# A change to a kernel

A Trainium2 kernel in raw Bass. Each change is traced through the code before it is run; then its result is given, and at the end why.

## The inputs

From the reference program:

~~~python
kernel_name = 'mk_flamingo_gated_d2_seqx_r8_74ca0c'
~~~

The reference program's inputs, by name, type and shape:

~~~text
x: float32 [128, 64, 128]
ctx_1024: float32 [128, 64, 128]
g_xattn: float32 [2]
g_ffn: float32 [2]
L0_xattn_Wq: float32 [128, 128]
L0_xattn_bq: float32 [128]
L0_xattn_Wk: float32 [128, 128]
L0_xattn_bk: float32 [128]
L0_xattn_Wv: float32 [128, 128]
L0_xattn_bv: float32 [128]
L0_xattn_Wo: float32 [128, 128]
L0_xattn_bo: float32 [128]
L0_ffn_W1: float32 [8, 128, 512]
L0_ffn_b1: float32 [8, 512]
L0_ffn_W2: float32 [8, 512, 128]
L0_ffn_b2: float32 [8, 128]
L1_xattn_W_vk: float32 [128, 128]
L1_xattn_b_vk: float32 [128]
L1_xattn_W_lk: float32 [128, 128]
L1_xattn_b_lk: float32 [128]
L1_xattn_W_vv: float32 [128, 128]
L1_xattn_b_vv: float32 [128]
L1_xattn_W_lv: float32 [128, 128]
L1_xattn_b_lv: float32 [128]
L1_ffn_gate_w: float32 [8, 128]
L1_ffn_gate_bias: float32 [8]
L1_ffn_w1: float32 [8, 128, 128]
L1_ffn_w3: float32 [8, 128, 128]
L1_ffn_w2: float32 [8, 128, 128]
L1_ffn_sw1: float32 [256, 128]
L1_ffn_sw3: float32 [256, 128]
L1_ffn_sw2: float32 [128, 256]
~~~

## The kernel

This version passes the check below. Parts that the changes do not touch are left out, as marked.

~~~python
from contextlib import ExitStack
import concourse.bass as bass
from concourse import mybir
F32 = mybir.dt.float32
F32R = mybir.dt.float32r
I32 = mybir.dt.int32
ALU = mybir.AluOpType
ACT = mybir.ActivationFunctionType
X = mybir.AxisListType.X
P = 128
D = 128
TILES = 4
CH = TILES * P
SEQ = 64
HEADS, HD = 16, 8
HH = HEADS * HEADS
E0, FJ = 8, 4
E1, SHARED = 8, 2
UNITS = SHARED + E1
# ... lines 20 to 25 stand in the diff
BROWS = BG + 8
CBVK, CBLK = 0, 1
# ... lines 28 to 30 left out
KMAX = 2 * max(BLOCKS)
GT = KMAX + 1
NT = [2 * s + 7 for s in BLOCKS]
# ... lines 34 to 51 left out
TICKS = C0[-1] + 18
CROSS = C0[0] - 4
# ... lines 54 to 60 stand in the diff
    return [(c, tick - C0[c]) for c in range(NC) if -4 <= tick - C0[c] < 8]
def d_parts(tick):
    return [(c, tick - C0[c] - 8) for c in range(NC) if 0 <= tick - C0[c] - 8 <= 8]
def has(c):
    return 0 <= c < NC
# ... lines 66 to 69 left out
        self.sem, self.per = sem, per
    def at(self, c, k=None):
        return c * self.per + (self.per if k is None else k)
# ... lines 73 to 120 left out
def build(nc, x, ctx_in, g_x, g_f, w_small, w1, w2, w13, w2u, bias_rows, bias_cols, bias2, out):
# ... lines 122 to 126 left out
    with ExitStack() as stack:
        def sb(name, shape, dt=F32):
            return stack.enter_context(nc.sbuf_tensor(name, shape, dt))
# ... lines 130 to 133 left out
        def signal(name, per=1):
            return Signal(sem(name), per)
        ws = sb("ws", [P, WSMALL])
# ... lines 137 to 139 left out
        brow, bcol = sb("brow", [P, BROWS]), sb("bcol", [P, 2])
        gates_raw, tg, tgh = sb("gates_raw", [P, 4]), sb("tg", [P, 4]), sb("tgh", [P, 1])
        ident, upper, ones = sb("ident", [P, P]), sb("upper", [P, P]), sb("ones", [P, P])
# ... lines 143 to 145 left out
        full_i, full = sb("full_i", [P, E0, KMAX], I32), sb("full", [P, E0, KMAX])
        tile_i, tile_f = sb("tile_i", [1, max(NT)], I32), sb("tile_f", [1, max(NT)])
# ... lines 148 to 161 stand in the diff
        hge = sb("hge", [P, TILES, TRUNC_MAX])
        heq = sb("heq", [P, TILES, E0, MOD_K])
# ... lines 164 to 182 left out
        hid = [sb(f"hid{i}", [P, FJ, RT]) for i in range(2)]
        x2s = [sb(f"x2s{i}", [P, 2, D]) for i in range(2)]
# ... lines 185 to 192 stand in the diff
        x3 = sb("x3", [P, TILES, D])
        xn3 = sb("xn3", [P, TILES, D])
# ... lines 195 to 204 left out
        raw = [hu[:, i, :] for i in range(2)]
        M = [bank("MA"), bank("MC")]
        ZB, YB = [bank("ZB0"), bank("ZB1")], bank("YB")
        ZD, YD = [bank("ZD0"), bank("ZD1")], bank("YD")
        small = YD
        unit_pair, unit_sums = [ZD, ZB], [YD, YB]
        def sm(name, i=0, n=None):
            at = SM[name].start + i
            return small[:, at:at + (SM[name].stop - SM[name].start if n is None else n)]
# ... lines 214 to 219 stand in the diff
        s_pool, s_act0, s_dve0 = sem("s_pool_consts"), sem("s_act_consts"), sem("s_dve_consts")
        PIECES = E0 + 5
        ld_raw = [signal(f"ld_raw{i}", 16) for i in range(2)]
        raw_hi, raw_lo = signal("raw_hi", 2), signal("raw_lo")
        st_w1 = [signal(f"st_w1_{i}", 16) for i in range(4)]
        m_full, m_free = [sem("ma_full"), sem("mc_full")], [sem("ma_free"), sem("mc_free")]
        ln_stats = [signal(f"ln_stats{k}", 3) for k in range(4)]
        ln_pair, ln_rstd = signal("ln_pair", 2), {k: signal(f"ln_rstd{k}", 2) for k in (2, 3)}
# ... lines 228 to 234 stand in the diff
        run_s = signal("run_start")
        slot_s = signal("slots_ready", 2)
        st_xs = [[signal(f"st_xs{i}_{j}", 16) for j in range(TILES)] for i in range(2)]
        tab_s, home_s = signal("table_ready", 13), signal("homes_ready", 4 + max(BLOCKS))
        st_zero, st_pad = signal("st_zero", 16 * len(BLOCKS)), signal("st_pad", 16 * E0)
        ld_xb = [signal(f"ld_xb{i}", 16) for i in range(3)]
        ld_w1 = [signal(f"ld_w1_{i}", 16) for i in range(2)]
        ld_w2 = [signal(f"ld_w2_{i}", 32) for i in range(2)]
        pe_bt, bt_hi_s, bt_lo_s = signal("pe_bt"), signal("bt_hi_ready"), signal("bt_lo_ready")
        pe_z, relu_s = signal("pe_z", FJ), signal("relu_ready", FJ)
        pe_y, x2_s = signal("pe_y"), signal("x2_ready")
        st_x2 = [signal(f"st_x2_{i}", 16) for i in range(2)]
        ld_x2 = [signal(f"ld_x2_{j}", 16) for j in range(TILES)]
# ... lines 248 to 256 left out
        def filled(eng, name, c):
            i, n = USE[name, c]
            eng.wait_ge(m_full[i], n)
            return M[i]
        def emptied(eng, name, c):
            i, n = USE[name, c]
            eng.wait_ge(m_free[i], n)
        def free_of(name, c):
            return m_free[USE[name, c][0]]
        CONV0 = 9
        def conv_piece(i):
            if i < E0:
                b = w1b[(i // 2) % 2]
# ... lines 270 to 276 stand in the diff
                b, i = TBLOCK[t], t - TILE0[TBLOCK[t]]
                if i == 0:
# ... lines 279 to 307 left out
            def pads(b):
                sp.wait_ge(tab_s.sem, tab_s.at(b))
                for g in range(E0):
                    v = sp.value_load(tab_pad[b][0:1, g:g + 1], min_val=0, max_val=ROWS - RT)
                    sp.dma_start(xs[b][bass.ds(v, RT)].rearrange("(k p) d -> p k d", p=P),
                                 zrow[:].unsqueeze(1).broadcast_to([P, 2, 2 * D])).then_inc(st_pad.sem, 16)
# ... lines 314 to 316 left out
            sp.dma_start(ctx_t[:], ctx_in[:, 0:CH]).then_inc(ld_ca.sem, 16)
            sp.dma_start(ws[:], w_small).then_inc(s_ws, 16)
            sp.dma_start(brow[:], bias_rows.partition_broadcast(P)).then_inc(s_rows, 16)
            sp.dma_start(bcol[:], bias_cols).then_inc(s_cols, 16)
            sp.dma_start(w2u_sb[:, :, :].rearrange("p a n -> p (a n)"), w2u).then_inc(s_w2u, 16)
            sp.wait_ge(s_pool, POOL_CONSTS)
            for b in range(len(BLOCKS)):
                sp.dma_start(xs[b][8 * GT * RT:ROWS].rearrange("(k p) d -> p k d", p=P),
                             zrow[:].unsqueeze(1).broadcast_to([P, 14, 2 * D])).then_inc(st_zero.sem, 16)
            for tick in range(TICKS):
                s, k = a_part(tick)
                p, a, r = s + 1, s, s - 1
                if k == 4 and has(p + 1):
                    filled(sp, "kv1", p)
                    sp.dma_start(ctx_t[:], ctx_in[:, (p + 1) * CH:(p + 2) * CH]).then_inc(ld_ca.sem, 16)
# ... lines 332 to 340 left out
                if 0 <= i < PIECES:
                    if i >= 2:
                        sp.wait_ge(raw_lo.sem, raw_lo.at(i - 2))
                    sp.dma_start(raw[i % 2], conv_piece(i)[0]).then_inc(ld_raw[i % 2].sem, 16)
                if 0 <= i - 2 < E0:
                    e = i - 2
                    sp.wait_ge(raw_lo.sem, raw_lo.at(e))
                    part = w1b[(e // 2) % 2][:, e % 2, :].bitcast(F32)
                    sp.dma_start(w1s[e], part).then_inc(st_w1[e % 4].sem, 16)
                    if e == 0:
                        sp.dma_start(w1s[E0], part).then_inc(st_w1[e % 4].sem, 16)
# ... lines 352 to 374 left out
                    if t + 2 < NTILES and TBLOCK[t + 2] == TBLOCK[t]:
                        load_w1(t + 2)
# ... lines 377 to 383 stand in the diff
                        sp.wait_ge(xd_s.sem, xd_s.at(d))
                        sp.dma_start(out_v[d], xd[:]).then_inc(st_out.sem, 16)
            sp.wait_ge(st_out.sem, st_out.at(NC - 1))
        @block.gpsimd
        def _(pool):
            def consts():
                pool.memset(ident[:], 0.0).then_inc(s_pool, 1)
                pool.memset(before[:], 1.0).then_inc(s_pool, 1)
                pool.memset(upper[:], 1.0).then_inc(s_pool, 1)
                pool.memset(ones[:], 1.0).then_inc(s_pool, 1)
                pool.memset(upto[:], 1.0).then_inc(s_pool, 1)
                pool.memset(below[:], float(RT)).then_inc(s_pool, 1)
                pool.memset(neghalf[:], -0.5).then_inc(s_pool, 1)
                pool.memset(blockdiag[:, 0:2, :], 0.0).then_inc(s_pool, 1)
                pool.memset(blockdiag[:, 2:4, :], 0.0).then_inc(s_pool, 1)
                pool.memset(zrow[:], 0.0).then_inc(s_pool, 1)
                pool.wait_ge(s_pool, 10)
                pool.affine_select(out=ident[:], in_=ident[:], compare_op=ALU.not_equal, fill=1.0, base=0,
                                   pattern=[[-1, P]], channel_multiplier=1).then_inc(s_pool, 1)
                pool.affine_select(out=before[:], in_=before[:], compare_op=ALU.is_ge, fill=0.0, base=-1,
                                   pattern=[[1, E1], [-1, E1]], channel_multiplier=0).then_inc(s_pool, 1)
                pool.affine_select(out=upper[:], in_=upper[:], compare_op=ALU.is_ge, fill=0.0, base=-1,
                                   pattern=[[1, P]], channel_multiplier=-1).then_inc(s_pool, 1)
                pool.affine_select(out=upto[:], in_=upto[:], compare_op=ALU.is_ge, fill=0.0, base=0,
                                   pattern=[[1, E0], [-1, E0]], channel_multiplier=0).then_inc(s_pool, 1)
                pool.affine_select(out=below[:], in_=below[:], compare_op=ALU.is_ge, fill=0.0, base=-1,
                                   pattern=[[1, E0], [-1, E0]], channel_multiplier=0).then_inc(s_pool, 1)
                pool.iota(thr_i[:], pattern=[[1, TRUNC_MAX]], base=1, channel_multiplier=0).then_inc(s_pool, 1)
                pool.iota(mod_i[:], pattern=[[1, E0], [E0, MOD_K]], base=-2 * E0, channel_multiplier=0).then_inc(s_pool, 1)
                pool.iota(base_i[:], pattern=[[GT * RT // P, E0]], base=0, channel_multiplier=0).then_inc(s_pool, 1)
                pool.iota(full_i[:], pattern=[[GT * RT, E0], [RT, KMAX]], base=0, channel_multiplier=0).then_inc(s_pool, 1)
                pool.iota(tile_i[:], pattern=[[1, max(NT)]], base=0, channel_multiplier=0).then_inc(s_pool, 1)
                pool.memset(run_end[:], 0.0).then_inc(s_pool, 1)
                pool.memset(ve01[:], 1.0).then_inc(s_pool, 1)
                pool.memset(nmean01[:], 0.0).then_inc(s_pool, 1)
                pool.wait_ge(s_pool, POOL_CONSTS)
            def norm_pair(s):
# ... lines 421 to 432 left out
                pool.tensor_tensor(out=nmr01[:].rearrange("p a j -> p (a j)"), in0=nmean01[:].rearrange("p a j -> p (a j)"),
                                   in1=rstd01[:].rearrange("p a j -> p (a j)"), op=ALU.mult).then_inc(ln_pair.sem, 1)
            def norm(k, c):
# ... lines 436 to 438 left out
                pool.tensor_tensor(out=rstd23[:, k - 2, :], in0=ve23[:, k - 2, :], in1=neghalf[:, 0:TILES], op=ALU.pow).then_inc(ln_rstd[k].sem, 1)
                pool.wait_ge(ln_rstd[k].sem, ln_rstd[k].at(c, 1))
# ... lines 441 to 451 stand in the diff
                                   in0=q.unsqueeze(2).broadcast_to([P, HEADS, HEADS, HD]),
                                   in1=kk.unsqueeze(1).broadcast_to([P, HEADS, HEADS, HD]),
                                   op=ALU.mult).then_inc(pool_qk.sem, 1)
# ... lines 455 to 465 stand in the diff
            def scatter(r):
# ... lines 467 to 469 left out
                for j in range(TILES):
                    pool.indirect_dma_start(xs[b], bass.IndirectOffsetOnAxis(ap=slots[:, r, j:j + 1], axis=0),
                                            xrow[r % 2][:, j, :], None).then_inc(st_xs[r % 2][j].sem, 16)
            def gather(c, js):
                b = BLOCK_OF[c]
                last = TILE0[b] + NT[b] - 1
                for t in (last - 1, last):
                    pool.wait_ge(st_x2[t % 2].sem, st_x2[t % 2].at(t // 2))
                pool.wait_ge(home_s.sem, home_s.at(b))
                if has(c - 2):
                    emptied(pool, "att", c - 2)
                for j in js:
                    pool.indirect_dma_start(x2[c % 2][:, j, :], None, x2d[b],
                                            bass.IndirectOffsetOnAxis(ap=homes[:, c, j:j + 1], axis=0)).then_inc(ld_x2[j].sem, 16)
            consts()
            for tick in range(TICKS):
# ... lines 486 to 489 left out
                for c, kc in c_parts(tick):
                    if kc == -1:
                        norm(2, c)
# ... lines 493 to 503 stand in the diff
                        gather(c, (0, 1))
                    if kc == -3:
                        gather(c, (2, 3))
        @block.scalar
        def _(act):
            def weights():
                act.wait_ge(s_ws, 16)
# ... lines 511 to 516 stand in the diff
                elif k == 1:
                    act.wait_ge(ln_pair.sem, ln_pair.at(c + 2))
# ... lines 519 to 521 left out
                for j in range(TILES):
                    last = act.activation(dst(j), src(j), ACT.Identity, bias=nmr[:, j:j + 1], scale=rstd[:, j:j + 1])
                last.then_inc(ln_done[k].sem, 1)
# ... lines 525 to 530 stand in the diff
            def relus(n, js):
                t, e = n // 2, n % 2
# ... lines 533 to 535 left out
                act.wait_ge(pe_z.sem, pe_z.at(n, js[-1] + 1))
                for j in js:
                    act.activation(hid[n % 2][:, j, :], ZB[j // 2][:, (j % 2) * RT:(j % 2 + 1) * RT], ACT.Relu,
                                   bias=w2b[t % 2][:, e, FJ * D + j:FJ * D + j + 1]).then_inc(relu_s.sem, 1)
            def sorted_high(t):
                if ("bt", t) in USE:
                    filled(act, "bt", t)
# ... lines 543 to 547 left out
                act.activation(bt_hi[t % 2][:], b[:, 0:RT], ACT.Copy).then_inc(bt_hi_s.sem, 1)
            def exp_heads(a, pair):
                act.wait_ge(sub0.sem, sub0.at(a, 2 * pair + 2))
                sv = s0[:, 2 * pair:2 * pair + 2, :, :].rearrange("p t h e -> p (t h e)")
                act.activation(sv, sv, ACT.Exp, scale=HD ** -0.5).then_inc(exp0.sem, 1)
# ... lines 553 to 558 left out
            act.activation(tg[:], gates_raw[:], ACT.Tanh).then_inc(s_act0, 1)
            weights()
            act.wait_ge(s_cols, 16)
            for tick in range(TICKS):
# ... lines 563 to 570 left out
                    sorted_high(t)
                if k == 1 and has(r):
# ... lines 573 to 580 stand in the diff
                    if has(r):
                        row = xrow[r % 2]
                        normed(1, lambda j: row[:, j, D:2 * D], lambda j: row[:, j, 0:D], r)
                if k == 5:
                    if has(a):
# ... lines 586 to 591 stand in the diff
                    act.wait_ge(ld_raw[i % 2].sem, ld_raw[i % 2].at(i // 2))
                    if 4 <= i < E0:
                        act.wait_ge(st_w1[i % 4].sem, 32 if i % 4 == 0 else 16)
                    act.activation(hi, raw[i % 2], ACT.Copy).then_inc(raw_hi.sem, 1)
# ... lines 596 to 602 stand in the diff
                    if kc == 1:
                        with_bias(vk_t[:], "vk", c, CBVK)
                    if kc == 2:
# ... lines 606 to 608 left out
                        emptied(act, "sc", c)
                        act.activation(sc_sb[:], sc_sb[:], ACT.Exp, scale=D ** -0.5).then_inc(exp1.sem, 1)
                    if kc == 4:
                        plain(blockdiag_t[:, :, :].rearrange("p j n -> p (j n)"), "bdt", c)
# ... lines 613 to 618 left out
                for c, kc in c_parts(tick):
# ... lines 620 to 625 left out
                    if kc == 7:
# ... lines 627 to 632 left out
                        act.activation(ut_hi[:], b[:], ACT.Copy).then_inc(ut_hi_s.sem, 1)
# ... lines 634 to 639 left out
        def _(dve):
            def consts():
                def step(ins):
                    ins.then_inc(s_dve0, 1)
                dve.wait_ge(s_pool, POOL_CONSTS)
                step(dve.tensor_copy(thr[:], thr_i[:]))
                step(dve.tensor_copy(modv[:], mod_i[:]))
                step(dve.tensor_copy(base[:], base_i[:]))
                step(dve.tensor_copy(full[:], full_i[:]))
                step(dve.tensor_copy(tile_f[:], tile_i[:]))
                dve.wait_ge(s_act0, 1)
# ... lines 651 to 656 stand in the diff
                ve, nmean = (ve01[:, k, :], nmean01[:, k, :]) if k < 2 else (ve23[:, k - 2, :], nmean23[:, k - 2, :])
                mv = sm("mv", 8 * k, 8).rearrange("p (j n) -> p j n", j=TILES) if k < 2 else mv23[:, k - 2]
                for j in range(TILES):
                    last = dve.bn_stats(stats[:, k, j, :], src(j))
                last.then_inc(ln_stats[k].sem, 1)
                dve.wait_ge(ln_stats[k].sem, ln_stats[k].at(c, 1))
                for j in range(TILES):
                    last = dve.bn_aggr(mv[:, j, :], stats[:, k, j, :])
                last.then_inc(ln_stats[k].sem, 1)
# ... lines 666 to 672 left out
                dve.tensor_scalar(nmean, mv[:, :, 0], -1.0, None, ALU.mult)
                dve.tensor_scalar(ve, mv[:, :, 1], EPS, None, ALU.add).then_inc(ln_stats[k].sem, 1)
            def queries(p):
                b = filled(dve, "q", p)
                dve.tensor_tensor(out=q_sb[p % 2][:], in0=tiles(b), in1=brow[:, BQ:BQ + D].unsqueeze(1).broadcast_to([P, TILES, D]),
                                  op=ALU.add).then_inc(free_of("q", p), 1)
            def keys_values(p, half):
                b = filled(dve, f"kv{half}", p)
                dve.tensor_tensor(out=kv_sb[p % 2][:, 2 * half:2 * half + 2, :],
# ... lines 682 to 691 stand in the diff
                dve.tensor_reduce(out=mx0[:, ts, :], in_=s0[:, ts, :, :], axis=X, op=ALU.max).then_inc(sub0.sem, 1)
                dve.wait_ge(sub0.sem, sub0.at(a, 2 * pair + 1))
                sv = s0[:, ts, :, :].rearrange("p t h e -> p (t h) e")
                m = mx0[:, ts, :].rearrange("p t h -> p (t h)")
                dve.tensor_tensor(out=sv, in0=sv, in1=m.unsqueeze(2).broadcast_to([P, 2 * HEADS, HEADS]),
                                  op=ALU.subtract).then_inc(sub0.sem, 1)
            def head_sum(a, pair):
                ts = slice(2 * pair, 2 * pair + 2)
                dve.wait_ge(exp0.sem, exp0.at(a, pair + 1))
                dve.tensor_reduce(out=sum0[:, ts, :], in_=s0[:, ts, :, :], axis=X, op=ALU.add).then_inc(rec0_s.sem, 1)
# ... lines 702 to 709 stand in the diff
                dve.wait_ge(av_sum.sem, av_sum.at(a, 2 * pair + 2))
                dve.wait_ge(rec0_s.sem, rec0_s.at(a, 2 * pair + 2))
                o = o_sb[a % 2][:, ts, :].rearrange("p t (h d) -> p (t h) d", h=HEADS)
                rc = rec0[:, ts, :].rearrange("p t h -> p (t h)")
                dve.tensor_tensor(out=o, in0=o, in1=rc.unsqueeze(2).broadcast_to([P, 2 * HEADS, HD]),
                                  op=ALU.mult).then_inc(o_ready.sem, 1)
            def attended(r):
                dve.wait_ge(ld_xr[r % 2].sem, ld_xr[r % 2].at(r // 2))
                b = filled(dve, "wo", r)
                xv = xrow[r % 2][:, :, 0:D]
                dve.scalar_tensor_tensor(out=xv, in0=tiles(b), scalar=tg[:, 0:1], in1=xv, op0=ALU.mult, op1=ALU.add).then_inc(free_of("wo", r), 1)
            def pick_group(r):
# ... lines 722 to 728 left out
                dve.tensor_reduce(out=sm("hsum"), in_=row[:, :, D:D + 2], axis=X, op=ALU.add).then_inc(s, 1)
# ... lines 730 to 733 left out
                dve.scalar_tensor_tensor(out=hle, in0=hs, scalar=-1.0, in1=th_, op0=ALU.mult, op1=ALU.is_ge).then_inc(s, 1)
                dve.wait_ge(pick.sem, pick.at(r, 3))
                dve.tensor_tensor(out=hge[:], in0=hge[:], in1=hle, op=ALU.subtract).then_inc(s, 1)
                dve.wait_ge(pick.sem, pick.at(r, 4))
                dve.tensor_reduce(out=sm("htr"), in_=hge[:], axis=X, op=ALU.add).then_inc(s, 1)
                dve.wait_ge(pick.sem, pick.at(r, 5))
                dve.tensor_tensor(out=heq[:], in0=sm("htr").unsqueeze(2).unsqueeze(3).broadcast_to([P, TILES, E0, MOD_K]),
                                  in1=modv[:].unsqueeze(1).broadcast_to([P, TILES, E0, MOD_K]), op=ALU.is_equal).then_inc(s, 1)
                dve.wait_ge(pick.sem, pick.at(r, 6))
                dve.tensor_reduce(out=o[:, 0:TILES, :], in_=heq[:], axis=X, op=ALU.add).then_inc(s, 1)
                dve.wait_ge(pick.sem, pick.at(r, 7))
                total = o.rearrange("p j g -> p g j")
                if r in LAST:
                    if BLOCK_OF[r] > 0:
                        filled(dve, "totals", LAST[BLOCK_OF[r] - 1])
                    dve.tensor_reduce(out=run_end[:], in_=total, axis=X, op=ALU.add).then_inc(s, 1)
                else:
                    dve.tensor_reduce(out=oh[r + 1][:, TILES, :], in_=total, axis=X, op=ALU.add).then_inc(s, 1)
            def pick_slots(r):
                b = filled(dve, "rank", r)
                dve.tensor_tensor(out=spick[:], in0=b[:, 0:TILES * E0].rearrange("p (j g) -> p j g", j=TILES), in1=oh[r][:, 0:TILES, :],
                                  op=ALU.mult).then_inc(free_of("rank", r), 1)
                emptied(dve, "rank", r)
                dve.tensor_reduce(out=slot_f[:, r, :], in_=spick[:], axis=X, op=ALU.add).then_inc(slot_s.sem, 1)
                dve.wait_ge(slot_s.sem, slot_s.at(r, 1))
                dve.tensor_copy(slots[:, r, :], slot_f[:, r, :]).then_inc(slot_s.sem, 1)
            def table(r):
# ... lines 761 to 766 left out
                dve.tensor_tensor(out=t_cmp[:], in0=bank_[:, 0:E0].unsqueeze(2).broadcast_to([P, E0, KMAX]), in1=full[:], op=ALU.is_gt).then_inc(s, 1)
# ... lines 768 to 820 left out
            def biased(row, dst, *use):
                b = filled(dve, *use)
                dve.tensor_tensor(out=dst[:], in0=tiles(b), in1=brow[:, row:row + D].unsqueeze(1).broadcast_to([P, TILES, D]),
                                  op=ALU.add).then_inc(free_of(*use), 1)
# ... lines 825 to 847 left out
                dve.scalar_tensor_tensor(out=x3[:], in0=tiles(b), scalar=tg[:, 1:2], in1=x2[c % 2][:], op0=ALU.mult, op1=ALU.add).then_inc(free_of("att", c), 1)
# ... lines 849 to 859 left out
            def route_tokens(d):
# ... lines 861 to 882 left out
                dve.tensor_reduce(out=rank[:], in_=cmp_gt[:], axis=X, op=ALU.add).then_inc(r, 1)
                dve.wait_ge(route.sem, route.at(d, 10))
                dve.scalar_tensor_tensor(out=gate[:], in0=rank[:], scalar=2.0, in1=scg[:], op0=ALU.is_lt, op1=ALU.mult).then_inc(r, 1)
                dve.wait_ge(route.sem, route.at(d, 11))
            def unit_gated(d, u):
# ... lines 888 to 893 left out
                dve.tensor_tensor(out=hu[:, u % 2, :], in0=su[:, u % 2, :], in1=unit_pair[PAIR[d, u][0]][1][:], op=ALU.mult).then_inc(hu_s.sem, 1)
            def unit_sum(d, u):
                if u == 0:
                    return
                if u == 1:
# ... lines 899 to 901 left out
                    dve.scalar_tensor_tensor(out=xd[:], in0=tiles(unit_sums[SUM[d, u][0]]), scalar=tg[:, 3:4], in1=x3[:], op0=ALU.mult, op1=ALU.add).then_inc(xd_s.sem, 1)
# ... lines 903 to 906 left out
                for j in range(TILES):
                    last = dve.scalar_tensor_tensor(out=xd[:, j, :], in0=b[:, j * P:(j + 1) * P], scalar=gate[:, j, u - SHARED:u - SHARED + 1],
                                                    in1=xd[:, j, :], op0=ALU.mult, op1=ALU.add)
                last.then_inc(xd_s.sem, 1)
# ... lines 911 to 916 left out
            for tick in range(TICKS):
# ... lines 918 to 935 left out
                if k == 3:
                    if has(a):
                        head_scores(a, 2)
                    if has(r):
# ... lines 940 to 954 stand in the diff
                    if has(r):
                        pick_group(r)
                if k == 6:
                    if has(a):
# ... lines 959 to 966 stand in the diff
                    if has(r):
                        pick_slots(r)
# ... lines 969 to 971 left out
                i = tick - CONV0 - 1
# ... lines 973 to 979 stand in the diff
                    if kd == 0:
                        logits_max(d)
                for c, kc in c_parts(tick):
                    if kc == -2:
# ... lines 984 to 986 left out
                    if kc == 2:
                        biased(BVV, vv_sb, "vv", c)
                    if kc == 3:
# ... lines 990 to 995 left out
                    sorted_low(t)
# ... lines 997 to 1007 stand in the diff
                        dve.wait_ge(ut_hi_s.sem, ut_hi_s.at(c))
                        b = filled(dve, "xt3", c)
                        dve.tensor_tensor(out=ut_lo[:], in0=b[:], in1=ut_hi[:].bitcast(F32), op=ALU.subtract).then_inc(free_of("xt3", c), 1)
# ... lines 1011 to 1013 left out
        def _(pe):
# ... lines 1015 to 1022 left out
            def full(name, c):
                return m_full[USE[name, c][0]]
            def transposes(bank_, src):
                for j in range(TILES):
                    last = pe.transpose(bank_[:, j * P:(j + 1) * P], src[:, j, :], ident[:])
                return last
            def by_token(bank_, t, w, width, which=range(TILES), start=True):
                for n, j in enumerate(which):
                    last = pe.matmul(bank_[:, n * width:(n + 1) * width], t[:, j * P:(j + 1) * P], ws[:, w:w + width], start=start, stop=start or j == which[-1])
                return last
            def three(dst, l_hi, l_lo, r_hi, r_lo):
                pe.matmul(dst, l_hi, r_hi, start=True, stop=False)
                pe.matmul(dst, l_lo, r_hi, start=False, stop=False)
                return pe.matmul(dst, l_hi, r_lo, start=False, stop=True)
            def sorted_t(t):
                if ("bt", t) in USE:
# ... lines 1039 to 1046 stand in the diff
                for kk in range(2):
                    last = pe.transpose(b[:, kk * P:(kk + 1) * P], xb[t % 3][:, kk, D:2 * D], ident[:])
                last.then_inc(done, 1)
            def expert_in(n, js):
                t, e = n // 2, n % 2
                if ("bt", t) in USE:
                    emptied(pe, "bt", t)
# ... lines 1054 to 1056 left out
                if n > 0:
                    pe.wait_ge(relu_s.sem, relu_s.at(n - 1, js[-1] + 1))
# ... lines 1059 to 1062 left out
            def expert_out(n):
# ... lines 1064 to 1070 left out
                for kk in range(2):
                    for f in range(FJ):
                        last = pe.matmul(YB[:, kk * P:(kk + 1) * P], hid[n % 2][:, f, kk * P:(kk + 1) * P], w2b[t % 2][:, e, f * D:(f + 1) * D],
                                         start=False, stop=(e == 1 and kk == 1 and f == FJ - 1))
                last.then_inc(pe_y.sem, 1)
            def unit_in(d, u):
                pair, earlier = PAIR[d, u]
                for i, (old, done) in enumerate(((silu_s, pe_up), (hu_s, pe_gate))):
# ... lines 1079 to 1083 left out
                    three(unit_pair[pair][i][:], w13_hi[:, ns], w13_lo[:, ns], ut_hi[:], ut_lo[:]).then_inc(done.sem, 1)
            def unit_out(d, u):
# ... lines 1086 to 1096 left out
                for j in range(TILES):
                    js = slice(j * P, (j + 1) * P)
                    if u == 1:
                        for v in range(SHARED):
                            last = pe.matmul(b[:, js], hu[:, v, js], w2u_sb[:, v, :], start=(v == 0), stop=(v == SHARED - 1))
                    else:
                        last = pe.matmul(b[:, js], hu[:, u % 2, js], w2u_sb[:, u, :], start=True, stop=True)
                last.then_inc(pe_f.sem, 1)
            def unit_half(d, pos):
                if pos in UNIT_OUT:
# ... lines 1107 to 1112 stand in the diff
                    if name == "ot":
                        pe.wait_ge(o_ready.sem, o_ready.at(c))
# ... lines 1115 to 1132 stand in the diff
                        cols = TILES * E0
                        pe.matmul(b[:, 0:cols], upper[:], o[:, 0:TILES, :], start=True, stop=False)
                        pe.matmul(b[:, 0:cols], ones[:], o[:, TILES, :].unsqueeze(1).broadcast_to([P, TILES, E0]), start=False, stop=False)
                        for j in range(TILES - 1):
                            last = pe.matmul(b[:, (j + 1) * E0:cols], ones[:], o[:, j, :].unsqueeze(1).broadcast_to([P, TILES - 1 - j, E0]),
                                             start=False, stop=(j == TILES - 2))
                        last.then_inc(full(name, c), 1)
                    if name == "totals":
                        pe.matmul(b[:, 0:E0], ones[:], run_end[:], start=True, stop=True).then_inc(full(name, c), 1)
            def cross(name, c):
                b = fill(name, c)
                done = full(name, c)
                if name == "lg":
                    emptied(pe, "xt3", c)
                    for j in range(TILES):
                        js = slice(j * P, (j + 1) * P)
                        cols = slice(2 * j * E1, 2 * (j + 1) * E1)
                        pe.matmul(b[:, cols], ut_hi[:, js], wg_parts[:], start=True, stop=False)
                        last = pe.matmul(b[:, cols], ut_lo[:, js], wg_high[:], start=False, stop=True)
                    last.then_inc(done, 1)
                if name == "lk":
                    pe.wait_ge(ld_cc.sem, ld_cc.at(c))
                    pe.matmul(b[:], ws[:, WLK:WLK + P], ctx2_t[:], start=True, stop=True).then_inc(done, 1)
                if name == "xt2":
                    pe.wait_ge(ln_done[2].sem, ln_done[2].at(c))
                    transposes(b, xn2).then_inc(done, 1)
                if name == "vk":
                    emptied(pe, "xt2", c)
                    pe.matmul(b[:], ws[:, WVK:WVK + P], xt2[:], start=True, stop=True).then_inc(done, 1)
                if name == "sc":
                    emptied(pe, "vk", c)
                    emptied(pe, "lk", c)
                    for j in range(TILES):
                        for h in range(2):
                            ts = slice(j * P + h * SEQ, j * P + (h + 1) * SEQ)
                            last = pe.matmul(b[h * SEQ:(h + 1) * SEQ, j * SEQ:(j + 1) * SEQ], vk_t[:, ts], lk_t[:, ts], start=True, stop=True)
# ... lines 1169 to 1183 stand in the diff
                    emptied(pe, "val", c)
                    for j in range(TILES):
                        last = pe.matmul(b[:, j * P:(j + 1) * P], blockdiag_t[:, j, :], u_sb[:, j, :], start=True, stop=True)
                    last.then_inc(done, 1)
                if name == "xt3":
                    pe.wait_ge(ln_done[3].sem, ln_done[3].at(c))
                    transposes(b, xn3).then_inc(done, 1)
            pe.wait_ge(s_pool, POOL_CONSTS)
            pe.wait_ge(s_ws, 16)
            pe.wait_ge(s_rows, 16)
            pe.wait_ge(s_dve0, DVE_CONSTS)
# ... lines 1195 to 1223 left out
def kernel(x, ctx_1024, g_xattn, g_ffn, L0_xattn_Wq, L0_xattn_bq, L0_xattn_Wk, L0_xattn_bk, L0_xattn_Wv, L0_xattn_bv,
# ... lines 1225 to 1256 left out
    ins = [nc.dram_tensor(k, v.shape, mybir.dt.from_np(v.dtype), kind="ExternalInput").ap() for k, v in arrays.items()]
# ... lines 1258 to 1261 left out
~~~

## The check

Each version is built for the chip and then run in the instruction-level simulator with its race detector on. The run must end, and the outputs must be finite and agree with the reference within bounds. A version can fail by a data race, a semaphore race, a deadlock, NaN or inf, wrong values, a read of memory that it has not written, or a refusal by the build. The simulator fills memory that was never written with NaN and refuses most reads of bytes that still belong to an earlier tile.

## Change 1, to the kernel above

~~~diff
--- before.py
+++ after.py
@@ -20,6 +20,7 @@
 TRUNC_MAX = 17
 MOD_K = 5
 EPS = 1e-5
+PT = TILES - 1
 WQ, WKV, WO, WVK, WLK, WVV, WLV, WG = 0, 128, 384, 512, 640, 768, 896, 1024
 WSMALL = WG + 8
 BQ, BKV, BO, BVV, BLV, BG = 0, 128, 384, 512, 640, 768
@@ -54,7 +55,7 @@
 UNIT_IN = {1: 0, 2: 1, 4: 2, 5: 3, 7: 4, 8: 5, 10: 6, 11: 7, 13: 8, 14: 9}
 UNIT_OUT = {pos + 2: u for pos, u in UNIT_IN.items()}
 C_FIRST = {0: "lk", 1: "vk", 2: "vv", 4: "bdt"}
-C_LATER = {0: "xt2", 1: "sc", 2: "lv", 4: "val", 5: "att", 7: "xt3"}
+C_LATER = {0: "xt2", 1: "sc", 4: "val", 5: "att", 7: "xt3"}
 def a_part(tick):
     return tick // 8 - 1, tick % 8
 def c_parts(tick):
@@ -148,14 +149,15 @@
         upto, below = sb("upto", [1, E0, E0]), sb("below", [P, E0, E0])
         before = sb("before", [P, E1, E1])
         neghalf = sb("neghalf", [P, 2 * TILES])
+        ones_r, bias_hi, bias_lo = sb("ones_r", [1, P], F32R), sb("bias_hi", [1, BVV], F32R), sb("bias_lo", [1, BVV], F32R)
         zrow = sb("zrow", [P, 2 * D])
         x0 = sb("x0", [P, TILES, D])
         xn0 = sb("xn0", [P, TILES, D])
         ctx_t, xt0, ot = (sb(n, [P, CH]) for n in ("ctx_t", "xt0", "ot"))
         q_sb = [sb(f"q_sb{i}", [P, TILES, D]) for i in range(2)]
         o_sb = q_sb
-        kv_sb = [sb(f"kv_sb{i}", [P, TILES, 2 * D]) for i in range(2)]
-        prod = sb("prod", [P, 2, HH * HD])
+        kv_sb = [sb(f"kv_sb{i}", [P, PT, 2 * D]) for i in range(2)]
+        prod, own_prod = sb("prod", [P, 2, HH * HD]), sb("own_prod", [P, HH * HD])
         s0 = sb("s0", [P, TILES, HEADS, HEADS])
         sum0 = sb("sum0", [P, TILES, HEADS])
         xrow = [sb(f"xrow{i}", [P, TILES, 2 * D]) for i in range(2)]
@@ -185,8 +187,7 @@
         x2 = [sb(f"x2_{i}", [P, TILES, D]) for i in range(2)]
         xn2 = sb("xn2", [P, TILES, D])
         xt2, ctx2_t, vk_t, lk_t = (sb(n, [P, CH]) for n in ("xt2", "ctx2_t", "vk_t", "lk_t"))
-        vv_sb, lv_sb = sb("vv_sb", [P, TILES, D]), sb("lv_sb", [P, TILES, D])
-        u_sb = lv_sb
+        vv_sb, u_sb = sb("vv_sb", [P, TILES, D]), sb("u_sb", [P, TILES, D])
         sc_sb = sb("sc_sb", [P, TILES, SEQ])
         mx1, sum1, rec1 = (sb(n, [P, TILES]) for n in ("mx1", "sum1", "rec1"))
         blockdiag, blockdiag_t = sb("blockdiag", [P, TILES, P]), sb("blockdiag_t", [P, TILES, P])
@@ -214,6 +215,7 @@
         mx0, rec0 = (sm(n).rearrange("p (t h) -> p t h", t=TILES) for n in ("mx", "rec"))
         hle = sm("hle").rearrange("p (t n) -> p t n", t=TILES)
         slot_f = sm("slot").rearrange("p (c t) -> p c t", t=TILES)
+        kv_own = [ZD[1][:, i * 2 * D:(i + 1) * 2 * D] for i in range(2)]
         def tiles(b):
             return b[:, :].rearrange("p (j d) -> p j d", j=TILES)
         s_ws, s_rows, s_cols, s_g, s_w2u = (sem(f"s_{n}") for n in ("ws", "rows", "cols", "g", "w2u"))
@@ -228,7 +230,8 @@
         ln_done = [signal(f"ln_done{k}") for k in range(4)]
         ld_x, ld_ca = signal("ld_x", 16), signal("ld_ctx_a", 16)
         ld_xr = [signal(f"ld_xrow{i}", 16) for i in range(2)]
-        pool_qk, pool_av = signal("pool_qk", TILES), signal("pool_av", TILES)
+        pool_qk, pool_av = signal("pool_qk", PT), signal("pool_av", PT)
+        own_qk, own_av = signal("own_qk"), signal("own_av")
         score0, sub0, exp0, rec0_s = signal("score0", TILES), signal("sub0", 4), signal("exp0", 2), signal("rec0_s", 4)
         av_sum, o_ready = signal("av_sum", TILES), signal("o_ready", 2)
         pick = signal("expert_pick", 8)
@@ -270,7 +273,7 @@
                 return w1[:, i * 512:(i + 1) * 512], b[:, i % 2, 0:512], b[:, i % 2, 512:1024]
             ns = slice((i - E0) * 512, (i - E0 + 1) * 512)
             return w13[:, ns], w13_hi[:, ns], w13_lo[:, ns]
-        POOL_CONSTS, DVE_CONSTS = 23, 7
+        POOL_CONSTS, DVE_CONSTS = 23, 8
         @block.sync
         def _(sp):
             def load_tile(t):
@@ -377,7 +380,7 @@
                 for c, k in c_parts(tick):
                     if k == -2:
                         if has(c - 1):
-                            filled(sp, "lv", c - 1)
+                            filled(sp, "val", c - 1)
                         sp.dma_start(ctx2_t[:], ctx_in[:, c * CH:(c + 1) * CH]).then_inc(ld_cc.sem, 16)
                 for d in range(NC):
                     if tick == C0[d] + 17:
@@ -441,11 +444,10 @@
                 pool.tensor_tensor(out=nmr23[:, k - 2, :], in0=nmean23[:, k - 2, :], in1=rstd23[:, k - 2, :], op=ALU.mult).then_inc(ln_rstd[k].sem, 1)
             def times_k(a, t):
                 emptied(pool, "q", a)
-                if t < 2:
-                    if has(a - 1):
-                        pool.wait_ge(av_sum.sem, av_sum.at(a - 1, 3 + t))
-                else:
-                    pool.wait_ge(score0.sem, score0.at(a, t - 1))
+                if t == 2:
+                    pool.wait_ge(score0.sem, score0.at(a, 1))
+                elif has(a - 1):
+                    pool.wait_ge(av_sum.sem, av_sum.at(a - 1, 2 + t))
                 q = q_sb[a % 2][:, t, :].rearrange("p (h d) -> p h d", h=HEADS)
                 kk = kv_sb[a % 2][:, t, 0:D].rearrange("p (e d) -> p e d", e=HEADS)
                 pool.tensor_tensor(out=prod[:, t % 2, :].rearrange("p (h e d) -> p h e d", h=HEADS, e=HEADS),
@@ -455,11 +457,11 @@
             def times_v(a, t):
                 pool.wait_ge(exp0.sem, exp0.at(a, 1 + t // 2))
                 if t < 2:
-                    pool.wait_ge(score0.sem, score0.at(a, 3 + t))
+                    pool.wait_ge(score0.sem, score0.at(a, 2 + t))
                 else:
-                    pool.wait_ge(av_sum.sem, av_sum.at(a, t - 1))
+                    pool.wait_ge(av_sum.sem, av_sum.at(a, 1))
                 v = kv_sb[a % 2][:, t, D:2 * D].rearrange("p (d e) -> p d e", e=HEADS)
-                pool.tensor_tensor(out=prod[:, t % 2, :].rearrange("p (h d e) -> p h d e", h=HEADS, e=HEADS),
+                pool.tensor_tensor(out=prod[:, (t + 1) % 2, :].rearrange("p (h d e) -> p h d e", h=HEADS, e=HEADS),
                                    in0=s0[:, t, :, :].unsqueeze(2).broadcast_to([P, HEADS, HD, HEADS]),
                                    in1=v.unsqueeze(1).broadcast_to([P, HEADS, HD, HEADS]),
                                    op=ALU.mult).then_inc(pool_av.sem, 1)
@@ -493,11 +495,11 @@
                     if kc == 7:
                         norm(3, c)
                 if has(a):
-                    if k < 4:
+                    if k < PT:
                         times_k(a, k)
-                    else:
+                    if 4 <= k < 4 + PT:
                         times_v(a, k - 4)
-                if k == 0 and has(r - 1):
+                if k == 3 and has(r - 1):
                     scatter(r - 1)
                 for c, kc in c_parts(tick):
                     if kc == -4:
@@ -511,6 +513,10 @@
                 act.activation(wg_parts[:, 0:E1], ws[:, WG:WSMALL], ACT.Copy)
                 act.activation(wg_high[:, E1:2 * E1], ws[:, WG:WSMALL], ACT.Copy, scale=0.0)
                 act.activation(wg_high[:, 0:E1], ws[:, WG:WSMALL], ACT.Copy).then_inc(s_act0, 1)
+                act.wait_ge(s_pool, POOL_CONSTS)
+                act.activation(ones_r[:], ones[0:1, :], ACT.Copy)
+                act.wait_ge(s_rows, 16)
+                act.activation(bias_hi[:], brow[0:1, 0:BVV], ACT.Copy).then_inc(s_act0, 1)
             def normed(k, dst, src, c):
                 if k == 0:
                     act.wait_ge(ln_pair.sem, ln_pair.at(c))
@@ -525,6 +531,13 @@
             def plain(dst, name, c):
                 b = filled(act, name, c)
                 act.activation(dst, b[:], ACT.Copy).then_inc(free_of(name, c), 1)
+            def keys_values(p, half):
+                b = filled(act, f"kv{half}", p)
+                n = PT - 2 if half else 2
+                last = act.activation(kv_sb[p % 2][:, 2 * half:2 * half + n, :].rearrange("p j d -> p (j d)"), b[:, 0:n * 2 * D], ACT.Copy)
+                if half:
+                    last = act.activation(kv_own[p % 2], b[:, n * 2 * D:2 * 2 * D], ACT.Copy)
+                last.then_inc(free_of(f"kv{half}", p), 1)
             def with_bias(dst, name, c, col):
                 b = filled(act, name, c)
                 act.activation(dst, b[:], ACT.Identity, bias=bcol[:, col:col + 1]).then_inc(free_of(name, c), 1)
@@ -573,8 +586,11 @@
                     plain(ot[:], "ot", r)
                 if k == 2 and has(a):
                     exp_heads(a, 0)
+                if k == 3 and has(p):
+                    keys_values(p, 0)
                 if k == 4:
                     if has(p):
+                        keys_values(p, 1)
                         if has(p - 1):
                             filled(act, "xt0", p - 1)
                         normed(0, lambda j: xn0[:, j, :], lambda j: x0[:, j, :], p)
@@ -586,6 +602,8 @@
                         exp_heads(a, 1)
                     if has(p):
                         plain(xt0[:], "xt0", p)
+                if k == 6 and has(p):
+                    plain(q_sb[p % 2][:, :, :].rearrange("p j d -> p (j d)"), "q", p)
                 i = tick - CONV0 - 1
                 if 0 <= i < PIECES:
                     hi = conv_piece(i)[1]
@@ -596,7 +614,7 @@
                     act.wait_ge(raw_hi.sem, raw_hi.at(i, 1))
                     if i >= 2:
                         act.wait_ge(raw_lo.sem, raw_lo.at(i - 2))
-                    act.activation(ZD[i % 2][:], hi.bitcast(F32), ACT.Copy).then_inc(raw_hi.sem, 1)
+                    act.activation(ZB[i % 2][:], hi.bitcast(F32), ACT.Copy).then_inc(raw_hi.sem, 1)
                 for c, kc in c_parts(tick):
                     if kc == 0:
                         with_bias(lk_t[:], "lk", c, CBLK)
@@ -651,6 +669,8 @@
                 step(dve.tensor_scalar(tgh[:], tg[:, 2:3], 0.5, None, ALU.mult))
                 dve.wait_ge(s_act0, 2)
                 step(dve.tensor_tensor(out=wg_parts[:, E1:2 * E1], in0=ws[:, WG:WSMALL], in1=wg_parts[:, 0:E1].bitcast(F32), op=ALU.subtract))
+                dve.wait_ge(s_act0, 3)
+                step(dve.tensor_tensor(out=bias_lo[:], in0=brow[0:1, 0:BVV], in1=bias_hi[:].bitcast(F32), op=ALU.subtract))
                 dve.wait_ge(s_dve0, DVE_CONSTS)
                 dve.wait_ge(s_rows, 16)
             def norm_stats(k, src, c):
@@ -682,10 +702,29 @@
                                   in0=b[:, :].rearrange("p (j d) -> p j d", j=2),
                                   in1=brow[:, BKV:BKV + 2 * D].unsqueeze(1).broadcast_to([P, 2, 2 * D]),
                                   op=ALU.add).then_inc(free_of(f"kv{half}", p), 1)
+            def own_times_k(a):
+                emptied(dve, "q", a)
+                q = q_sb[a % 2][:, PT, :].rearrange("p (h d) -> p h d", h=HEADS)
+                kk = kv_own[a % 2][:, 0:D].rearrange("p (e d) -> p e d", e=HEADS)
+                dve.tensor_tensor(out=own_prod[:].rearrange("p (h e d) -> p h e d", h=HEADS, e=HEADS),
+                                  in0=q.unsqueeze(2).broadcast_to([P, HEADS, HEADS, HD]),
+                                  in1=kk.unsqueeze(1).broadcast_to([P, HEADS, HEADS, HD]),
+                                  op=ALU.mult).then_inc(own_qk.sem, 1)
+            def own_times_v(a):
+                dve.wait_ge(exp0.sem, exp0.at(a, 2))
+                v = kv_own[a % 2][:, D:2 * D].rearrange("p (d e) -> p d e", e=HEADS)
+                dve.tensor_tensor(out=own_prod[:].rearrange("p (h d e) -> p h d e", h=HEADS, e=HEADS),
+                                  in0=s0[:, PT, :, :].unsqueeze(2).broadcast_to([P, HEADS, HD, HEADS]),
+                                  in1=v.unsqueeze(1).broadcast_to([P, HEADS, HD, HEADS]),
+                                  op=ALU.mult).then_inc(own_av.sem, 1)
             def head_scores(a, t):
-                dve.wait_ge(pool_qk.sem, pool_qk.at(a, t + 1))
+                if t < PT:
+                    dve.wait_ge(pool_qk.sem, pool_qk.at(a, t + 1))
+                else:
+                    dve.wait_ge(own_qk.sem, own_qk.at(a))
+                src = prod[:, t % 2, :] if t < PT else own_prod[:]
                 dve.tensor_reduce(out=s0[:, t, :, :].rearrange("p h e -> p (h e)"),
-                                  in_=prod[:, t % 2, :].rearrange("p (g d) -> p g d", d=HD), axis=X, op=ALU.add).then_inc(score0.sem, 1)
+                                  in_=src.rearrange("p (g d) -> p g d", d=HD), axis=X, op=ALU.add).then_inc(score0.sem, 1)
             def head_max(a, pair):
                 ts = slice(2 * pair, 2 * pair + 2)
                 dve.wait_ge(score0.sem, score0.at(a, 2 * pair + 2))
@@ -702,8 +741,12 @@
                 dve.wait_ge(rec0_s.sem, rec0_s.at(a, 2 * pair + 1))
                 dve.reciprocal(rec0[:, ts, :], sum0[:, ts, :]).then_inc(rec0_s.sem, 1)
             def head_out(a, t):
-                dve.wait_ge(pool_av.sem, pool_av.at(a, t + 1))
-                dve.tensor_reduce(out=o_sb[a % 2][:, t, :], in_=prod[:, t % 2, :].rearrange("p (g e) -> p g e", e=HEADS),
+                if t < PT:
+                    dve.wait_ge(pool_av.sem, pool_av.at(a, t + 1))
+                else:
+                    dve.wait_ge(own_av.sem, own_av.at(a))
+                src = prod[:, (t + 1) % 2, :] if t < PT else own_prod[:]
+                dve.tensor_reduce(out=o_sb[a % 2][:, t, :], in_=src.rearrange("p (g e) -> p g e", e=HEADS),
                                   axis=X, op=ALU.add).then_inc(av_sum.sem, 1)
             def head_scale(a, pair):
                 ts = slice(2 * pair, 2 * pair + 2)
@@ -940,15 +983,13 @@
                         row = xrow[r % 2]
                         emptied(dve, "wo", r)
                         norm_stats(1, lambda j: row[:, j, 0:D], r)
-                    if has(p):
-                        keys_values(p, 0)
+                    if has(a):
+                        own_times_k(a)
                 if k == 4:
                     if has(a):
                         head_scores(a, 3)
                         head_max(a, 1)
                         head_sum(a, 0)
-                    if has(p):
-                        keys_values(p, 1)
                 if k == 5:
                     if has(a):
                         head_out(a, 0)
@@ -959,8 +1000,7 @@
                         head_out(a, 1)
                         head_sum(a, 1)
                         head_scale(a, 0)
-                    if has(p):
-                        queries(p)
+                        own_times_v(a)
                 if k == 7:
                     if has(a):
                         head_out(a, 2)
@@ -973,7 +1013,7 @@
                 if 0 <= i < PIECES:
                     lo = conv_piece(i)[2]
                     dve.wait_ge(raw_hi.sem, raw_hi.at(i))
-                    dve.tensor_tensor(out=lo, in0=raw[i % 2], in1=ZD[i % 2][:], op=ALU.subtract).then_inc(raw_lo.sem, 1)
+                    dve.tensor_tensor(out=lo, in0=raw[i % 2], in1=ZB[i % 2][:], op=ALU.subtract).then_inc(raw_lo.sem, 1)
                 if tick - 1 in STEP and STEP[tick - 1] % 2 == 1:
                     expert_sum(STEP[tick - 1] // 2)
                 for d, kd in d_parts(tick):
@@ -997,11 +1037,8 @@
                 for c, kc in c_parts(tick):
                     if kc == 1:
                         score_max(c)
-                    if kc == 2:
-                        biased(BLV, lv_sb, "lv", c)
                     if kc == 4:
-                        b = filled(dve, "val", c)
-                        dve.tensor_tensor(out=u_sb[:], in0=tiles(b), in1=lv_sb[:], op=ALU.add).then_inc(free_of("val", c), 1)
+                        biased(BLV, u_sb, "val", c)
                     if kc == 5:
                         residual3(c)
                     if kc == 7:
@@ -1039,8 +1076,9 @@
                     b, done = fill("bt", t), full("bt", t)
                 else:
                     b = ZD[0]
-                    pe.wait_ge(raw_lo.sem, raw_lo.at(PIECES - 1))
-                    if t > 0:
+                    if t == 0:
+                        pe.wait_ge(raw_lo.sem, raw_lo.at(PIECES - 1))
+                    else:
                         pe.wait_ge(bt_lo_s.sem, bt_lo_s.at(t - 1))
                     done = pe_bt.sem
                 pe.wait_ge(ld_xb[t % 3].sem, ld_xb[t % 3].at(t // 3))
@@ -1107,6 +1145,10 @@
                     unit_out(d, UNIT_OUT[pos])
                 if pos in UNIT_IN:
                     unit_in(d, UNIT_IN[pos])
+            def bias_rows_of(dst, at, n, times):
+                out_ = dst.rearrange("p (j d) -> p j d", j=times)
+                for n_, part in enumerate((bias_hi, bias_lo)):
+                    pe.matmul(out_, ones_r[:], part[:, at:at + n].unsqueeze(1).broadcast_to([1, times, n]), start=(n_ == 0), stop=False)
             def attention(tick):
                 for _, name, c in tail_uses(tick):
                     b = fill(name, c)
@@ -1115,18 +1157,20 @@
                         transposes(b, o_sb[c % 2]).then_inc(full(name, c), 1)
                     if name == "wo":
                         emptied(pe, "ot", c)
-                        pe.matmul(b[:], ones[0:1, :], brow[0:1, BO:BO + D].unsqueeze(1).broadcast_to([1, TILES, D]), start=True, stop=False)
+                        bias_rows_of(b[:, :], BO, D, TILES)
                         by_token(b, ot, WO, D, start=False).then_inc(full(name, c), 1)
                     if name in ("kv0", "kv1"):
                         half = int(name[2])
                         pe.wait_ge(ld_ca.sem, ld_ca.at(c))
-                        by_token(b, ctx_t, WKV, 2 * D, (2 * half, 2 * half + 1)).then_inc(full(name, c), 1)
+                        bias_rows_of(b[:, :], BKV, 2 * D, 2)
+                        by_token(b, ctx_t, WKV, 2 * D, (2 * half, 2 * half + 1), start=False).then_inc(full(name, c), 1)
                     if name == "xt0":
                         pe.wait_ge(ln_done[0].sem, ln_done[0].at(c))
                         transposes(b, xn0).then_inc(full(name, c), 1)
                     if name == "q":
                         emptied(pe, "xt0", c)
-                        by_token(b, xt0, WQ, D).then_inc(full(name, c), 1)
+                        bias_rows_of(b[:, :], BQ, D, TILES)
+                        by_token(b, xt0, WQ, D, start=False).then_inc(full(name, c), 1)
                     if name == "rank":
                         o = oh[c]
                         pe.wait_ge(pick.sem, pick.at(c))
@@ -1169,15 +1213,15 @@
                     last.then_inc(done, 1)
                 if name == "vv":
                     by_token(b, xt2, WVV, D).then_inc(done, 1)
-                if name == "lv":
-                    by_token(b, ctx2_t, WLV, D).then_inc(done, 1)
                 if name == "bdt":
                     pe.wait_ge(bd_s.sem, bd_s.at(c))
                     transposes(b, blockdiag).then_inc(done, 1)
                 if name == "val":
                     emptied(pe, "vv", c)
                     for j in range(TILES):
-                        last = pe.matmul(b[:, j * P:(j + 1) * P], blockdiag[:, j, :], vv_sb[:, j, :], start=True, stop=True)
+                        js = slice(j * P, (j + 1) * P)
+                        pe.matmul(b[:, js], ctx2_t[:, js], ws[:, WLV:WLV + D], start=True, stop=False)
+                        last = pe.matmul(b[:, js], blockdiag[:, j, :], vv_sb[:, j, :], start=False, stop=True)
                     last.then_inc(done, 1)
                 if name == "att":
                     emptied(pe, "bdt", c)
~~~

### Trace

1. Diff, in order.
- `PT` = 3; `C_LATER` loses "lv".
- New SBUF `ones_r`, `bias_hi`, `bias_lo`, `own_prod`, `u_sb`; `kv_sb` shrinks to 3 tiles; `lv_sb` goes.
- `kv_own`: two 256-column halves of PSUM bank ZD[1].
- `pool_qk`, `pool_av` count 3; new `own_qk`, `own_av`; `DVE_CONSTS` 8.
- SP waits on "val" instead of "lv" before reloading `ctx2_t`.
- Pool: `times_k`/`times_v` for 3 tiles, new `prod` slots, `scatter` at k == 3.
- ACT: bias constants, `keys_values` at k 3 and 4, the `q` copy at k 6, conversion scratch ZD to ZB.
- DVE: `bias_lo`, `own_times_k` at k 3, `own_times_v` at k 6, `queries` and `keys_values` calls removed, u from "val".
- PE: raw_lo wait only at t == 0, bias matmuls for wo, kv and q, "val" accumulates lv.

2. Constants. DVE steps: five copies, tgh, wg_parts, bias_lo = 8, equal to `DVE_CONSTS`. `s_act0`: tanh 1, wg_high 2, bias_hi 3; DVE waits for 3. ACT reads `ones` after `s_pool` and `brow` after `s_rows`. `ones_r` comes before `bias_hi` on strict-FIFO ACT, and PE waits for all 8 DVE steps. Closed.

3. Bias matmuls. The hi part has start=True over all 512 columns; lo and the products have start=False. `by_token(start=False)` keeps start off and stops on the last tile. Hi/lo are F32R of [1, up to 256] broadcast to 512 moving columns, one bank. "val" starts at each j, which clears the bank's bits but keeps the data; tile j-1 is already complete, so nothing is lost.

4. `prod` slots. times_k 0,1,2 use 0,1,0; times_v 0,1,2 use 1,0,1.
- times_k 0 waits av_sum(a-1) 2: head_out 1 read slot 0. times_k 1 waits 3: head_out 2 read slot 1. times_k 2 waits score0 1.
- times_v 0 waits score0 2 (slot 1 read), times_v 1 waits 3 (slot 0 read), times_v 2 waits av_sum 1.
- head_out reads `(t + 1) % 2`, matching. `score0` and `av_sum` still receive 4 per chunk. The counts agree.

5. `own_prod` is only touched by DVE. Its first product is awaited through own_qk. own_times_v waits exp0 at 2, which follows sub0, which follows head_scores(a,3). Its reader waits own_av. The reuse is covered.

6. Could ACT overwrite q or kv too soon? q_sb[p % 2] last held chunk r's o_sb. ACT's `plain(ot[:], "ot", r)` at k 1 follows PE's transposes, which follow `o_ready` and thus all head_out(r). ACT at k 3, 4 and 6 comes later. So kv_sb, the same half of kv_own, and q are safe in bytes.

7. Conversion in ZB: ACT writes ZB[i % 2] only after raw_lo(i-2); the other bank is DVE's. PE's wait at t == 0 for raw_lo(PIECES-1) precedes the printed expert writes. The later dropped waits repeated the same target.

8. "lv" removal: ctx2_t is read by "val" and SP waits for filled "val" of c-1. `u_sb` is written by DVE from filled "val". C0 spacing is in omitted lines, as are the scatter's slot reload and PAIR, which decides when units write ZD[1]; none is assumed.

9. Does anything order the two engines in bank ZD[1]? ACT at k 4 of chunk a executes `act.activation(kv_own[p % 2], b[:, n * 2 * D:2 * 2 * D], ACT.Copy)`, with p = a+1. DVE at k 3 executes own_times_k(a), which reads `kv_own[a % 2][:, 0:D]`. For a = 0: DVE reads columns 0:128 at tick 11, ACT writes columns 256:512 at tick 12, all 128 partitions. The bytes are disjoint, but 512 fp32 columns are one 2 KiB bank.

10. The Trainium skill's PSUM page says two engines on the same bank and quadrant at once collide, even with disjoint columns and with ACT against DVE; a guard must go by bank. Ticks are only program positions, so a semaphore chain from own_times_k(0)'s completion to ACT's copy is needed.
- It increments `own_qk`; the only printed wait on that is DVE's own head_scores(a,3).
- A later DVE increment would also do. ACT's exp_heads(0,0) at k 2 needs sub0 2, from pair 0, whose scores precede tile 2; DVE reaches `own_times_k` after `head_scores(a, 2)`. exp_heads(a,1), which needs tile 3 and so own_qk, is at k 5 on ACT, after the copy.
- ACT's copy waits `filled(act, "kv1", p)`. PE's kv1 needs ctx_t, loaded after kv1(0) was filled, and a free M bank. kv0(1) and q(0) are now freed by ACT itself; there is no wo for r = -1. In later chunks wo is freed in `attended(r)`, which DVE has run before `norm_stats(1)` and thus before own_times_k.
- Conversion at tick 11 is i = 1 and has no raw_lo wait; at tick 12 it stands after keys_values.

11. Reverse direction: DVE's own_times_k(0) waits emptied "q" 0 at ACT tick 6, before this write, so it does not order them either. Nothing printed separates the pair. The next pair, own_times_v(a) at k 6 against the k 4 copy of the following period, is ordered through sub0 of chunk a+1.

12. Operand legality: DVE's products take one PSUM input with q or s0 in SBUF, which is permitted; GpSimd no longer reads tile 3, so it never touches PSUM. ACT writes fp32 to PSUM. No refusal appears.

13. Ranking: constants, slots and accumulation close. The remaining fault is an unordered ACT write and DVE read in ZD[1], met from chunk 0 onward. Omitted lines might add an ordering, and the bytes are disjoint, which leaves some doubt. The forecast is a data race in the form of a PSUM bank conflict.

Verdict before the run: it fails with a data race (chance of passing: 33 in 100).

### Result

The version failed with a data race.

~~~text
PsumBankConflict: PSUM bank conflict (core 0): Activation WRITE(ZD1) and the earlier DVE READ(ZD1) both use PSUM bank 6, partitions 0-31, and nothing orders them: the earlier instruction is DVE instruction #35 and engine Activation is only synchronized with DVE instructions through #32.
Prior Instruction I-7997 : DVE TensorTensor wait:S[mc_free]>=4 out=[dt.float32@own_prod_set:[[2048, 128], [1, 2048]]] in=[dt.float32@q_sb0_set+384:[[512, 128], [8, 16], [0, 16], [1, 8]], dt.float32@ZD1_set:[[512, 128], [0, 16], [1, 128]]] op=AluOpType.mult  update:S[own_qk]++1
Current Instruction I-5206 : ACT Activation out=[dt.float32@ZD1_set+256:[[512, 128], [1, 256]]] in=[dt.float32@MC_set+256:[[512, 128], [1, 256]], 0, 1, 0] func=ActivationFunctionType.Copy  update:S[mc_free]++1
~~~

## Trying a fix

Steps 9 and 10 found it: Activation I-5206 is chunk 1's `kv_own` copy, DVE I-7997 (#35) is `own_times_k(0)`, and ACT knows DVE only through #32. The copy has to wait for `own_qk` of chunk p - 1, at the only printed ACT write into ZD1.

~~~diff
--- before.py
+++ after.py
@@ -537,4 +537,6 @@
                 last = act.activation(kv_sb[p % 2][:, 2 * half:2 * half + n, :].rearrange("p j d -> p (j d)"), b[:, 0:n * 2 * D], ACT.Copy)
                 if half:
+                    if has(p - 1):
+                        act.wait_ge(own_qk.sem, own_qk.at(p - 1))
                     last = act.activation(kv_own[p % 2], b[:, n * 2 * D:2 * 2 * D], ACT.Copy)
                 last.then_inc(free_of(f"kv{half}", p), 1)
~~~

The wait orders each copy after the DVE read of the bank. It names a DVE product from k 3, which needs only the ACT q copy of the previous period, so no cycle appears. `own_times_v` is already ordered through `sub0` and `exp0`. Doubt remains about PE unit writes into ZD1, which rest on the left-out `PAIR`, and about the moved `scatter`; either could show a second fault. Chance of passing: 77 in 100.

The patched version passed the check.

The pass confirms the wait's cure and that `exp0` sufficed for `own_times_v`; the version was not run on a chip. Given up: the copy's overlap with `own_times_k`. The forecast's "needs only the ACT q copy" is false: DVE first runs `head_scores(a, 2)`, which waits on `pool_qk`. The guessed second faults around `PAIR` and `scatter` did not show. No other printed place needs the same mend.

## Why change 1 failed

The rule is the race detector's bank conflict and the Trainium skill's PSUM page: two engines must be ordered by bank and quadrant, even at disjoint columns. Before the change both chunks' keys and values lay in SBUF, in `kv_sb`, where disjoint bytes were enough. By that page a chip would be harmed whenever the accesses overlap in time: an error notification and mostly wrong data for the reader, while a write that collided only with a read landed intact.

The trace in hindsight. The forecast was right, and steps 9 and 10 decided it; their ticks and columns hold when recounted. Step 11 looked at `own_times_v(a)` against the following period's copy but left unexamined the same period's earlier copy, k 4 against k 6. There `exp0` at 2 is signalled by ACT at k 5, after the copy in its strict FIFO, and the patched version passed with no further wait. Step 8 names left-out lines without resting on them. The doubt in step 13 about hidden ordering is settled: the left-out lines did not order the pair.

To carry over. When a change parks two chunks' operands in halves of one PSUM bank, check that a semaphore chain orders every access by one engine with every access by another engine to the same bank and quadrant, since disjoint columns do not separate them. Here these were ACT's writes to one half and DVE's reads of the other.
